# A change to a kernel

A Trainium2 kernel in raw Bass. Each change is traced through the code before it is run; then its result is given, and at the end why.

## The inputs

From the reference program:

~~~python
kernel_name = 'mk_adj_resnorm_d2_adj_r2_151f9c'
~~~

The reference program's inputs, by name, type and shape:

~~~text
x: float32 [64, 128, 128]
adj: float32 [64, 128, 128]
L0_gnn_W1: float32 [256, 128]
L0_gnn_b1: float32 [128]
L0_gnn_W2: float32 [128, 128]
L0_gnn_b2: float32 [128]
L0_gnn_gamma: float32 [128]
L0_gnn_beta: float32 [128]
L1_gnn_W_w: float32 [128, 128]
L1_gnn_W_b: float32 [128]
L1_gnn_a_w: float32 [256]
L1_gnn_a_b: float32 []
~~~

## The kernel

This version passes the check below. Lines that stand in the diff are not repeated here, as marked.

~~~python
from contextlib import ExitStack
from math import sqrt
import concourse.bass as bass
from concourse import mybir
def gnn_pair_kernel(nc, x, adj, W1, b1, W2, b2, gamma, beta, Ww, Wb, aw, ab, out):
    F32 = mybir.dt.float32
    ALU = mybir.AluOpType
    ACT = mybir.ActivationFunctionType
    B, S, H = x.shape
    K = W2.shape[0]
    EPS = 1e-5
    UNIT = 8
    UNITS = S // UNIT
    QUART = 4
    QUARTS = S // QUART
    QPU = UNIT // QUART
    HRING = 4
    YRING = 4
    GROUPS, GROUP = 4, 32
    LAST = S - 1
# ... lines 21 to 28 stand in the diff
            return ctx.enter_context(nc.sbuf_tensor(name, shape, F32))
        def ps(name, shape):
            return ctx.enter_context(nc.psum_tensor(name, shape, F32))
        def sem(name):
            return ctx.enter_context(nc.semaphore(name))
        w1a, w1b = sb("w1a", [H, K]), sb("w1b", [H, K])
        w2, w2T = sb("w2", [K, K]), sb("w2T", [K, K])
        b1c, b2col, gcol = sb("b1c", [K, 1]), sb("b2col", [K, 1]), sb("gcol", [K, 1])
        beta_rows = sb("beta_rows", [S, K])
        ww, wbc = sb("ww", [K, K]), sb("wbc", [K, 1])
        a1c, a2c, abc = sb("a1c", [K, 1]), sb("a2c", [K, 1]), sb("abc", [S, 1])
        ident, ones = sb("ident", [S, S]), sb("ones", [S, S])
        house, centre = sb("house", [K, K]), sb("centre", [K, K])
        basis, basis_half = sb("basis", [K, K]), sb("basis_half", [K, K])
        b2c, b2c_rep = sb("b2c", [K, 1]), sb("b2c_rep", [K, S])
        gdiag = sb("gdiag", [K, K])
        a1rep, a2rep, wbrep, a12 = sb("a1rep", [K, S]), sb("a2rep", [K, S]), sb("wbrep", [K, S]), sb("a12", [K, 1])
        w_pair = sb("w_pair", [K, K])
        w_back = sb("w_back", [K, K])
        v1row, v2row = sb("v1row", [S, K]), sb("v2row", [S, K])
        score_c = sb("score_c", [S, 1])
        bnorm = sb("bnorm", [S, 1])
# ... lines 51 to 58 stand in the diff
        h = sb("h", [K, HRING, UNIT, S])
# ... lines 60 to 81 stand in the diff
        s_setup_dve = sem("setup_vector_steps")
        s_ready = sem("setup_done")
        s_two, s_zero, s_part = sem("twos_preset"), sem("wz_zeroed"), sem("parts_marked")
        x_loaded, adj_loaded, xres_loaded, stored = (
            [sem(f"{n}_{p}") for p in range(2)] for n in ("x_loaded", "adj_loaded", "xres_loaded", "out_stored"))
        xT_ps_s, adjT_ps_s, adjT_sb_s = sem("xT_in_psum"), sem("adjT_in_psum"), sem("adjT_in_sbuf")
# ... lines 88 to 111 stand in the diff
        @block.sync
        def _(sp):
            for b in range(2):
                sp.dma_start(x_in[:, b, :], x[b]).then_inc(x_loaded[b], 16)
                sp.dma_start(adj_in[:, b, :], adj[b]).then_inc(adj_loaded[b], 16)
                if b == 0:
# ... lines 118 to 124 stand in the diff
                    sp.wait_ge(adjT_ps_s, t + 1)
# ... lines 126 to 137 stand in the diff
        @block.gpsimd
        def _(pool):
            nc.gpsimd.memset(ident[:], 0.0).then_inc(s_const, 1)
            nc.gpsimd.memset(house[:], -1.0 / (K - sqrt(K))).then_inc(s_const, 1)
            nc.gpsimd.memset(ones[:], 1.0).then_inc(s_const, 1)
            pool.wait_ge(s_const, 3)
            nc.gpsimd.affine_select(out=ident[:], in_=ident[:], compare_op=ALU.not_equal, fill=1.0, base=0,
                                    pattern=[[-1, S]], channel_multiplier=1).then_inc(s_const, 1)
            nc.gpsimd.affine_select(out=house[:], in_=house[:], compare_op=ALU.not_equal, fill=1.0 / sqrt(K),
                                    base=-(K - 1), pattern=[[0, K]], channel_multiplier=1).then_inc(s_const, 1)
            nc.gpsimd.memset(epsc[:], EPS).then_inc(s_const, 1)
            def pair_weights(t, p, early):
                pool.wait_ge(rstd_ready, t)
                pool.wait_ge(adjT_sb_s, t)
                if early >= 2:
                    pool.wait_ge(agg_done, (t - 1) * CHUNKS)
                else:
                    pool.wait_ge(s_zero, 1)
                if early >= 3:
                    pool.wait_ge(eT_ready, t - 2)
                flat = wz[:]
                columns = bass.AP(flat.tensor, flat.offset,
                                  [list(flat.ap[0]), [CHUNKS * GROUP, GROUPS], [GROUP + CHUNK, CHUNKS], [1, CHUNK]])
# ... lines 161 to 170 stand in the diff
                        nc.gpsimd.memset(wz[:], 0.0).then_inc(s_zero, 1)
                    if u == 0:
                        pool.wait_ge(ab_sb_s, t + 1)
                    if not (early == 0 and u < HRING):
                        pool.wait_ge(y_in_psum, t * QUARTS + (u - HRING + 1) * QPU)
                    shape = [K, QPU, GROUPS, S]
                    a_now = aT[:, p, :].rearrange("k (g r) -> k r g", g=GROUPS)[:, u * QPU:(u + 1) * QPU, :]
                    nc.gpsimd.tensor_tensor(
                        h[:, u % HRING].rearrange("k (r g) s -> k r g s", g=GROUPS),
                        bT[:, p, :].unsqueeze(1).unsqueeze(1).broadcast_to(shape),
                        a_now.unsqueeze(3).broadcast_to(shape), ALU.add).then_inc(u_ready, 1)
            run_slots(pool, slot)
        @block.scalar
        def _(act):
            def copy(dst, src):
                return nc.scalar.activation(dst, src, ACT.Copy)
            def prep_copies(b, early):
                act.wait_ge(adjT_ps_s, b + 1)
                if early >= 1:
                    act.wait_ge(ab_ps_s, b)
                copy(xT[:], prep_ps[:, 0, :])
                if early >= 2:
                    act.wait_ge(w_ready, b - 1)
                    act.wait_ge(adjS_ready, b - 1)
            def relu(t, u):
                act.wait_ge(u_ready, t * UNITS + u + 1)
                nc.scalar.activation(h[:, u % HRING], h[:, u % HRING], ACT.Relu).then_inc(h_ready, 1)
            col = lambda a: a.rearrange("(p o) -> p o", o=1)
            act.dma_start(b2col[:], col(b2)).then_inc(s_w, 16)
            act.dma_start(w2[:], W2[:, :]).then_inc(s_w, 16)
            act.dma_start(gcol[:], col(gamma)).then_inc(s_w, 16)
            act.dma_start(ww[:], Ww[:, :]).then_inc(s_w, 16)
            act.dma_start(wbc[:], col(Wb)).then_inc(s_w, 16)
            act.dma_start(a1c[:], col(aw[0:K])).then_inc(s_w, 16)
# ... lines 205 to 251 stand in the diff
                            if k == 0 and early == 0:
                                act.wait_ge(s_two, 2)
                            act.wait_ge(y_in_psum, t * QUARTS + k + 1)
                            copy(y[:, p, k * QUART:(k + 1) * QUART, 0:LAST],
                                 y_ps[k % YRING][:, :, 0:LAST]).then_inc(y_stored, 1)
            run_slots(act, slot)
        @block.vector
        def _(dve):
            def project(b, p):
                dve.wait_ge(ab_ps_s, b + 1)
                nc.vector.tensor_copy(aT[:, p, :], prep_ps[:, 2, :])
                nc.vector.tensor_scalar(bT[:, p, :], prep_ps[:, 3, :], b1c[:, 0:1], None, ALU.add).then_inc(ab_sb_s, 1)
            for p in range(2):
                nc.vector.memset(y[:, p, :, LAST:S], 2.0).then_inc(s_two, 1)
            nc.vector.memset(x1e[:], 1.0).then_inc(s_setup_dve, 1)
            dve.wait_ge(s_const, 6)
            nc.vector.reduce_sum(part[:], ident[:].rearrange("p (c s) -> p s c", s=CHUNK), axis=mybir.AxisListType.X).then_inc(s_part, 1)
            nc.vector.tensor_scalar(centre[:], ident[:], -1.0 / K, None, ALU.add).then_inc(s_setup_dve, 1)
            nc.vector.tensor_tensor(basis[:], house[:], ident[:], ALU.add).then_inc(s_setup_dve, 1)
            dve.wait_ge(s_w, 16 * 9)
            nc.vector.tensor_scalar(gdiag[:], ident[:], gcol[:, 0:1], None, ALU.mult).then_inc(s_setup_dve, 1)
            nc.vector.tensor_scalar(a1rep[:], ones[:], a1c[:, 0:1], None, ALU.mult).then_inc(s_setup_dve, 1)
            nc.vector.tensor_scalar(a2rep[:], ones[:], a2c[:, 0:1], None, ALU.mult).then_inc(s_setup_dve, 1)
            nc.vector.tensor_scalar(wbrep[:], ones[:], wbc[:, 0:1], None, ALU.mult).then_inc(s_setup_dve, 1)
            nc.vector.tensor_tensor(a12[:], a1c[:], a2c[:], ALU.add).then_inc(s_setup_dve, 1)
            dve.wait_ge(s_setup_pe, 5)
            dve.wait_ge(s_setup_dve, 8)
            nc.vector.tensor_copy(b2c[:], att_ps[:, 0:1]).then_inc(s_setup_dve, 1)
            nc.vector.tensor_copy(basis[:, LAST:S], att_ps[:, 0:1]).then_inc(s_setup_dve, 1)
            dve.wait_ge(s_setup_dve, 10)
            nc.vector.tensor_scalar(b2c_rep[:], ones[:], b2c[:, 0:1], None, ALU.mult).then_inc(s_setup_dve, 1)
            nc.vector.tensor_copy(basis_half[:, 0:LAST], basis[:, 0:LAST]).then_inc(s_setup_dve, 1)
            nc.vector.tensor_scalar(basis_half[:, LAST:S], basis[:, LAST:S], 0.5, None, ALU.mult).then_inc(s_setup_dve, 1)
# ... lines 285 to 292 stand in the diff
            nc.vector.tensor_copy(w_pair[:], agg_ps[:, 0:K]).then_inc(s_ready, 1)
# ... lines 294 to 389 stand in the diff
                            dve.wait_ge(y_stored, t * QUARTS + k + 1)
                        for n in range(e % 2 * 2, e % 2 * 2 + 2):
                            i = k * QUART + n
                            last = nc.vector.tensor_tensor_reduce(
                                out=squares[:, k % YRING, n, :], in0=y_ps[k % YRING][:, n, :], in1=y[:, p, i, :],
                                scale=1.0, scalar=0.0, op0=ALU.mult, op1=ALU.add, accum_out=q[:, p, i:i + 1])
                        if e % 2 == 1:
                            last.then_inc(q_done, 1)
            run_slots(dve, slot)
        @block.tensor
        def _(pe):
            def mm(dst, lhsT, rhs, start=True, stop=True):
                return nc.tensor.matmul(dst, lhsT, rhs, start=start, stop=stop)
            def prep_transposes(b, p, loads, later):
                pe.wait_ge(x_loaded[p], loads)
                if later:
                    pe.wait_ge(ab_sb_s, b)
                nc.tensor.transpose(prep_ps[:, 0, :], x_in[:, p, :], ident[:]).then_inc(xT_ps_s, 1)
                pe.wait_ge(adj_loaded[p], loads)
                nc.tensor.transpose(prep_ps[:, 1, :], adj_in[:, p, :], ident[:]).then_inc(adjT_ps_s, 1)
            def prep_products(b):
                pe.wait_ge(adjT_sb_s, b + 1)
                mm(prep_ps[:, 2, :], w1a[:], xT[:])
                mm(prep_ps[:, 3, :], w1b[:], xT[:]).then_inc(ab_ps_s, 1)
            pe.wait_ge(s_const, 6)
            prep_transposes(0, 0, 16, False)
            pe.wait_ge(s_w, 16 * 9)
            pe.wait_ge(s_setup_dve, 8)
            mm(att_ps[:, 0:1], centre[:], b2col[:]).then_inc(s_setup_pe, 1)
            nc.tensor.transpose(tail_ps[:, 0, :], w2[:], ident[:]).then_inc(s_setup_pe, 1)
            mm(tail_ps[:, 1, :], a1rep[:], ww[:]).then_inc(s_setup_pe, 1)
            mm(tail_ps[:, 2, :], a2rep[:], ww[:]).then_inc(s_setup_pe, 1)
            mm(tail_ps[:, 3, 0:1], wbrep[:], a12[:]).then_inc(s_setup_pe, 1)
            pe.wait_ge(s_w1, 16 * 3)
            prep_products(0)
            pe.wait_ge(s_setup_dve, 14)
            mm(att_ps[:, 1:2], b2c_rep[:], b2c[:]).then_inc(s_setup_pe, 1)
            mm(agg_ps[:, 0:K], w2T[:], basis[:]).then_inc(s_setup_pe, 1)
            mm(agg_ps[:, K:2 * K], basis_half[:], gdiag[:]).then_inc(s_setup_pe, 1)
            pe.wait_ge(s_ready, 6)
            def weighted_sums(b_parity, chunk):
                y_chunk = y[:, b_parity, chunk * CHUNK * GROUPS:(chunk + 1) * CHUNK * GROUPS, :].rearrange(
                    "j (r g) m -> j r g m", g=GROUPS)
                for g in range(GROUPS):
# ... lines 434 to 455 stand in the diff
                            if not (early == 0 and k < YRING):
                                pe.wait_ge(q_done, t * QUARTS + k - YRING + 1)
# ... lines 458 to 465 stand in the diff
                                pe.wait_ge(w_ready, t)
                                if early >= 2:
                                    pe.wait_ge(o_stored, t - 1)
                            weighted_sums(1 - p, chunk)
            run_slots(pe, slot)
_INS = ["x", "adj", "L0_gnn_W1", "L0_gnn_b1", "L0_gnn_W2", "L0_gnn_b2", "L0_gnn_gamma", "L0_gnn_beta",
        "L1_gnn_W_w", "L1_gnn_W_b", "L1_gnn_a_w", "L1_gnn_a_b"]
def kernel(**inputs):
    import numpy as _np
    import concourse.bacc as _bacc
    from concourse import mybir as _mybir
    from concourse.bass_utils import run_bass_kernel_spmd as _run
    nc = _bacc.Bacc("TRN2", target_bir_lowering=False, num_devices=1)
    arrays, args = {}, []
    for name in _INS:
        a = _np.ascontiguousarray(inputs[name])
        if a.ndim == 0:
            a = a.reshape(1, 1)
        arrays[f"in_{name}_dram"] = a
        args.append(nc.dram_tensor(f"in_{name}_dram", a.shape, _mybir.dt.from_np(a.dtype), kind="ExternalInput").ap())
    out = nc.dram_tensor("out_dram", inputs["x"].shape, _mybir.dt.float32, kind="ExternalOutput").ap()
    gnn_pair_kernel(nc, *args, out)
    r = _run(nc, [arrays], core_ids=[0])
    return r.results[0]["out_dram"]
~~~

## The check

Each version is built for the chip and then run in the instruction-level simulator with its race detector on. The run must end, and the outputs must be finite and agree with the reference within bounds. A version can fail by a data race, a semaphore race, a deadlock, NaN or inf, wrong values, a read of memory that it has not written, or a refusal by the build. The simulator fills memory that was never written with NaN and refuses most reads of bytes that still belong to an earlier tile.

## Change 1, to the kernel above

~~~diff
--- before.py
+++ after.py
@@ -21,8 +21,8 @@
     PEEL, LOOP_END = 4, B - 2
     CHUNK = 4
     CHUNKS = GROUP // CHUNK
-    POOL_WEIGHTS_UNIT = 6
-    BURST = {7: range(0, CHUNKS // 2), 13: range(CHUNKS // 2, CHUNKS)}
+    POOL_WEIGHTS_UNIT, POOL_RESIDUAL_UNIT = 5, 7
+    BURST = {7: range(0, CHUNKS // 2), UNITS - 1: range(CHUNKS // 2, CHUNKS)}
     ctx = ExitStack()
     with ctx:
         def sb(name, shape):
@@ -51,8 +51,9 @@
         epsc = sb("epsc", [S, 1])
         x_in, adj_in = sb("x_in", [S, 2, H]), sb("adj_in", [S, 2, S])
         x_res, adj_res = sb("x_res", [S, 2, H]), sb("adj_res", [S, 2, S])
-        adj_sum, x_beta = sb("adj_sum", [S, 1]), sb("x_beta", [S, H])
+        adj_sum, beta_part, x_beta = sb("adj_sum", [S, 1]), sb("beta_part", [S, H]), sb("x_beta", [S, H])
         sj, si, si_cols, s_terms = sb("sj", [S, 1]), sb("si", [S, 1]), sb("si_cols", [S, S]), sb("s_terms", [S, 2, K])
+        vsum, vmean = sb("vsum", [S, 2]), sb("vmean", [S, 2])
         xT = sb("xT", [H, S])
         adjT, adjS = sb("adjT", [S, 2, S]), sb("adjS", [S, 2, S])
         aT, bT = sb("aT", [K, 2, S]), sb("bT", [K, 2, S])
@@ -60,22 +61,25 @@
         y = sb("y", [S, 2, S, K])
         squares = ctx.enter_context(nc.sbuf_tensor("squares", [S, YRING, QUART, K], mybir.dt.bfloat16))
         q = sb("q", [S, 2, S])
-        v, sd = sb("v", [S, S]), sb("sd", [S, S])
+        ln_v = sb("ln_v", [S, S])
         rstd = sb("rstd", [S, S])
         wz = sb("wz", [S, GROUPS, CHUNKS, GROUP])
         part = sb("part", [S, CHUNK])
         o_sb, oT_sb = sb("o_sb", [S, K]), sb("oT_sb", [K, S])
-        x1p, x1e = sb("x1p", [S, K]), sb("x1e", [S, K + 1])
-        st1, mv1, sd1, rs1 = sb("st1", [S, 6]), sb("mv1", [S, 2]), sb("sd1", [S, 1]), sb("rs1", [S, 1])
-        ex, eT = sb("ex", [S, S]), sb("eT", [S, S])
-        rz, x2p = sb("rz", [S, 1]), sb("x2p", [S, K])
-        st2, mv2, sd2, rs2 = sb("st2", [S, 6]), sb("mv2", [S, 2]), sb("sd2", [S, 1]), sb("rs2", [S, 1])
+        x1e = sb("x1e", [S, K + 1])
+        st1, mv1, ln1, rs1 = sb("st1", [S, 6]), sb("mv1", [S, 2]), sb("ln1", [S, 1]), sb("rs1", [S, 1])
+        eT = sb("eT", [S, S])
+        rz = sb("rz", [S, 1])
+        st2, mv2, ln2, rs2 = sb("st2", [S, 6]), sb("mv2", [S, 2]), sb("ln2", [S, 1]), sb("rs2", [S, 1])
         x_out = sb("x_out", [S, K])
         y_ps = [ps(f"y_ps{n}", [S, QUART, K]) for n in range(YRING)]
         agg_ps = ps("agg_ps", [S, 512])
         prep_ps = ps("prep_ps", [S, 4, 128])
         tail_ps = ps("tail_ps", [S, 4, 128])
         att_ps = ps("att_ps", [S, 512])
+        v = tail_ps[:, 2, :]
+        x1p = ex = att_ps[:, 2 * K:3 * K]
+        x2p = att_ps[:, 3 * K:4 * K]
         s_w, s_w1 = sem("weights_loaded"), sem("first_layer_weights_loaded")
         s_const = sem("constants_built")
         s_setup_pe = sem("setup_products")
@@ -88,24 +92,24 @@
         ab_ps_s, ab_sb_s = sem("ab_in_psum"), sem("ab_in_sbuf")
         u_ready, h_ready = sem("preact_ready"), sem("h_ready")
         y_in_psum, y_stored, q_done = sem("y_in_psum"), sem("y_stored"), sem("q_done")
-        v_ready, sd_ready, rstd_ready, w_ready, adjS_ready = sem("v_ready"), sem("sd_ready"), sem("rstd_ready"), sem("w_ready"), sem("adjS_ready")
+        v_ready, ln_v_ready, rstd_ready, w_ready, adjS_ready = sem("v_ready"), sem("ln_v_ready"), sem("rstd_ready"), sem("w_ready"), sem("adjS_ready")
         agg_done, o_part, o_stored, oT_ps_s, oT_sb_s, f_ps_s = sem("agg_done"), sem("o_part"), sem("o_stored"), sem("oT_in_psum"), sem("oT_in_sbuf"), sem("f_in_psum")
-        x1p_ready, st1_ready, mv1_ready, sd1_ready, rs1_ready = sem("x1p_ready"), sem("st1_ready"), sem("mv1_ready"), sem("sd1_ready"), sem("rs1_ready")
+        x1p_ready, st1_ready, mv1_ready, ln1_ready, rs1_ready = sem("x1p_ready"), sem("st1_ready"), sem("mv1_ready"), sem("ln1_ready"), sem("rs1_ready")
         x1_ready, score_ps_s = sem("x1_ready"), sem("scores_in_psum")
         ex_ready, eT_ready, att_done = sem("exp_ready"), sem("eT_ready"), sem("attention_in_psum")
-        rz_ready, x2p_ready, st2_ready, mv2_ready, sd2_ready, rs2_ready = sem("rz_ready"), sem("x2p_ready"), sem("st2_ready"), sem("mv2_ready"), sem("sd2_ready"), sem("rs2_ready")
-        adj_sum_ready, x_beta_ready, sj_ready, si_sum_ready, si_ready = (
-            sem(n) for n in ("adj_sum_ready", "x_beta_ready", "sj_ready", "si_sum_ready", "si_ready"))
+        rz_ready, x2p_ready, st2_ready, mv2_ready, ln2_ready, rs2_ready = sem("rz_ready"), sem("x2p_ready"), sem("st2_ready"), sem("mv2_ready"), sem("ln2_ready"), sem("rs2_ready")
+        adj_sum_ready, beta_part_ready, x_beta_ready, sj_ready, si_ready, si_cols_ready = (
+            sem(n) for n in ("adj_sum_ready", "beta_part_ready", "x_beta_ready", "sj_ready", "si_ready", "si_cols_ready"))
         s_passed = sem("statistics_wait_passed")
         out_ready = sem("out_ready")
         def run_slots(engine, slot):
             for t in range(PEEL):
-                slot(t, t // 2, t % 2, True, True, t >= 1, t >= 2, t >= 3, t)
+                slot(t, t // 2, t % 2, True, True, t >= 1, t >= 2, t)
             with engine.Fori(PEEL // 2, LOOP_END // 2) as pair:
                 for p in range(2):
-                    slot(pair * 2 + p, pair, p, True, True, True, True, True, PEEL)
-            for t in range(LOOP_END, B + 3):
-                slot(t, t // 2, t % 2, t < B, t + 1 < B, t <= B, t <= B + 1, True, PEEL)
+                    slot(pair * 2 + p, pair, p, True, True, True, True, PEEL)
+            for t in range(LOOP_END, B + 2):
+                slot(t, t // 2, t % 2, t < B, t + 1 < B, t <= B, True, PEEL)
         def nth16(half, p, off):
             return (half + (p + off) // 2 + 1) * 16
         block = ctx.enter_context(nc.Block())
@@ -118,7 +122,7 @@
                     sp.dma_start(w1a[:], W1[0:H, :]).then_inc(s_w1, 16)
                     sp.dma_start(w1b[:], W1[H:2 * H, :]).then_inc(s_w1, 16)
                     sp.dma_start(b1c[:], b1.rearrange("(p o) -> p o", o=1)).then_inc(s_w1, 16)
-            def slot(t, half, p, pairs, prep, gather, tail, finish, early):
+            def slot(t, half, p, pairs, prep, gather, tail, early):
                 if pairs and not (isinstance(t, int) and t + 2 >= B):
                     sp.wait_ge(xT_ps_s, t + 1)
                     sp.dma_start(x_in[:, p, :], x[bass.ds(t + 2, 1)].rearrange("o s h -> (o s) h")).then_inc(x_loaded[p], 16)
@@ -126,12 +130,12 @@
                     sp.dma_start(adj_in[:, p, :], adj[bass.ds(t + 2, 1)].rearrange("o s h -> (o s) h")).then_inc(adj_loaded[p], 16)
                 if gather:
                     if early >= 3:
-                        sp.wait_ge(x1p_ready, t - 2)
+                        sp.wait_ge(x_beta_ready, t - 2)
                     sp.dma_start(x_res[:, 1 - p, :], x[bass.ds(t - 1, 1)].rearrange("o s h -> (o s) h")).then_inc(xres_loaded[1 - p], 16)
                     sp.dma_start(adj_res[:, 1 - p, :], adj[bass.ds(t - 1, 1)].rearrange("o s h -> (o s) h")).then_inc(xres_loaded[1 - p], 16)
-                if finish:
-                    sp.wait_ge(out_ready, t - 2)
-                    sp.dma_start(out[bass.ds(t - 3, 1)].rearrange("o s h -> (o s) h"), x_out[:]).then_inc(stored[1 - p], 16)
+                if tail:
+                    sp.wait_ge(out_ready, t - 1)
+                    sp.dma_start(out[bass.ds(t - 2, 1)].rearrange("o s h -> (o s) h"), x_out[:]).then_inc(stored[p], 16)
             run_slots(sp, slot)
             for p in range(2):
                 sp.wait_ge(stored[p], 16 * (B // 2))
@@ -161,10 +165,14 @@
                 nc.gpsimd.tensor_tensor(columns, adjT[:, 1 - p, :].rearrange("j (g c s) -> j g c s", g=GROUPS, s=CHUNK),
                                         rstd[:].rearrange("j (c s g) -> j g c s", g=GROUPS, s=CHUNK), ALU.mult).then_inc(w_ready, 1)
                 nc.gpsimd.tensor_copy(adjS[:, 1 - p, :], adjT[:, 1 - p, :]).then_inc(adjS_ready, 1)
-            def slot(t, half, p, pairs, prep, gather, tail, finish, early):
+            def slot(t, half, p, pairs, prep, gather, tail, early):
                 for u in range(UNITS):
                     if gather and u == POOL_WEIGHTS_UNIT:
                         pair_weights(t, p, early)
+                    if tail and u == POOL_RESIDUAL_UNIT:
+                        pool.wait_ge(beta_part_ready, t - 1)
+                        pool.wait_ge(xres_loaded[p], nth16(half, p, -2) * 2)
+                        nc.gpsimd.tensor_tensor(x_beta[:], beta_part[:], x_res[:, p, :], ALU.add).then_inc(x_beta_ready, 1)
                     if not pairs:
                         continue
                     if early == 0 and u == HRING:
@@ -205,47 +213,57 @@
             act.dma_start(a2c[:], col(aw[K:2 * K])).then_inc(s_w, 16)
             act.dma_start(abc[:], ab.broadcast_to([S, 1])).then_inc(s_w, 16)
             act.dma_start(beta_rows[:], beta.rearrange("(o k) -> o k", o=1).broadcast_to([S, K])).then_inc(s_w, 16)
+            nc.scalar.preload_act_table_set("natural_log_exp_and_others")
             prep_copies(0, 0)
             copy(adjT[:, 0, :], prep_ps[:, 1, :]).then_inc(adjT_sb_s, 1)
             for u in range(2):
                 relu(0, u)
-            def slot(t, half, p, pairs, prep, gather, tail, finish, early):
+            def slot(t, half, p, pairs, prep, gather, tail, early):
                 for u in range(UNITS):
-                    if gather and u == 2:
-                        act.wait_ge(v_ready, t)
-                        if early >= 2:
-                            act.wait_ge(rstd_ready, t - 1)
-                        nc.scalar.activation(sd[:], v[:], ACT.Sqrt, bias=epsc[:, 0:1], scale=1.0 / K).then_inc(sd_ready, 1)
-                    if finish and u == 6:
-                        act.wait_ge(mv2_ready, t - 2)
-                        if early >= 4:
-                            act.wait_ge(rs2_ready, t - 3)
-                        nc.scalar.activation(sd2[:], mv2[:, 1:2], ACT.Sqrt, bias=epsc[:, 0:1]).then_inc(sd2_ready, 1)
-                    if tail and u == 6:
-                        act.wait_ge(oT_ps_s, t - 1)
-                        if early >= 3:
-                            act.wait_ge(f_ps_s, t - 2)
-                        copy(oT_sb[:], tail_ps[:, 0, :]).then_inc(oT_sb_s, 1)
-                    if prep and u == 7:
-                        prep_copies(t + 1, early + 1)
-                        copy(adjT[:, 1 - p, :], prep_ps[:, 1, :]).then_inc(adjT_sb_s, 1)
-                    if tail and u == 10:
-                        act.wait_ge(mv1_ready, t - 1)
-                        if early >= 3:
-                            act.wait_ge(rs1_ready, t - 2)
-                        nc.scalar.activation(sd1[:], mv1[:, 1:2], ACT.Sqrt, bias=epsc[:, 0:1]).then_inc(sd1_ready, 1)
-                    if tail and u == 14:
-                        act.wait_ge(score_ps_s, t - 1)
-                        if early >= 3:
-                            act.wait_ge(eT_ready, t - 2)
-                        act.wait_ge(sj_ready, t - 1)
-                        nc.scalar.activation(ex[:], tail_ps[:, 3, :], ACT.Exp, bias=sj[:, 0:1]).then_inc(ex_ready, 1)
                     if pairs:
                         ahead = u + 2
                         if ahead < UNITS:
                             relu(t, ahead)
                         elif prep:
                             relu(t + 1, ahead - UNITS)
+                    if gather and u == 0:
+                        act.wait_ge(v_ready, t)
+                        nc.scalar.activation(ln_v[:], v, ACT.Ln, bias=epsc[:, 0:1], scale=1.0 / K).then_inc(ln_v_ready, 1)
+                        act.wait_ge(ln_v_ready, t)
+                        if early >= 2:
+                            act.wait_ge(w_ready, t - 1)
+                        nc.scalar.activation(rstd[:], ln_v[:], ACT.Exp, scale=-0.5).then_inc(rstd_ready, 1)
+                    if tail and u == 2:
+                        act.wait_ge(adj_sum_ready, t - 1)
+                        if early >= 3:
+                            act.wait_ge(x_beta_ready, t - 2)
+                        nc.scalar.activation(beta_part[:], beta_rows[:], ACT.Identity, scale=adj_sum[:, 0:1]).then_inc(beta_part_ready, 1)
+                    if tail and u == 3:
+                        act.wait_ge(oT_ps_s, t - 1)
+                        if early >= 3:
+                            act.wait_ge(f_ps_s, t - 2)
+                        copy(oT_sb[:], tail_ps[:, 0, :]).then_inc(oT_sb_s, 1)
+                    if tail and u == 6:
+                        act.wait_ge(mv1_ready, t - 1)
+                        nc.scalar.activation(ln1[:], mv1[:, 1:2], ACT.Ln, bias=epsc[:, 0:1]).then_inc(ln1_ready, 1)
+                        act.wait_ge(ln1_ready, t - 1)
+                        nc.scalar.activation(rs1[:], ln1[:], ACT.Exp, scale=-0.5).then_inc(rs1_ready, 1)
+                    if prep and u == 7:
+                        prep_copies(t + 1, early + 1)
+                        copy(adjT[:, 1 - p, :], prep_ps[:, 1, :]).then_inc(adjT_sb_s, 1)
+                    if tail and u == 8:
+                        act.wait_ge(si_ready, t - 1)
+                        nc.scalar.activation(si_cols[:], ones[:], ACT.Identity, scale=si[:, 0:1]).then_inc(si_cols_ready, 1)
+                    if tail and u == 10:
+                        act.wait_ge(score_ps_s, t - 1)
+                        act.wait_ge(sj_ready, t - 1)
+                        nc.scalar.activation(ex, tail_ps[:, 3, :], ACT.Exp, bias=sj[:, 0:1]).then_inc(ex_ready, 1)
+                    if tail and u == 14:
+                        act.wait_ge(mv2_ready, t - 1)
+                        nc.scalar.activation(ln2[:], mv2[:, 1:2], ACT.Ln, bias=epsc[:, 0:1]).then_inc(ln2_ready, 1)
+                        act.wait_ge(ln2_ready, t - 1)
+                        nc.scalar.activation(rs2[:], ln2[:], ACT.Exp, scale=-0.5).then_inc(rs2_ready, 1)
+                    if pairs:
                         for k in range(u * QPU, (u + 1) * QPU):
                             if k == 0 and early >= 2:
                                 act.wait_ge(agg_done, (t - 1) * CHUNKS)
@@ -285,8 +303,12 @@
             nc.vector.tensor_copy(w2T[:], tail_ps[:, 0, :]).then_inc(s_setup_dve, 1)
             dve.wait_ge(s_w1, 16 * 3)
             project(0, 0)
-            nc.vector.tensor_copy(v1row[:], tail_ps[:, 1, :]).then_inc(s_ready, 1)
-            nc.vector.tensor_copy(v2row[:], tail_ps[:, 2, :]).then_inc(s_ready, 1)
+            nc.vector.reduce_sum(vsum[:], tail_ps[:, 1:3, :], axis=mybir.AxisListType.X).then_inc(s_setup_dve, 1)
+            dve.wait_ge(s_setup_dve, 15)
+            nc.vector.tensor_scalar(vmean[:], vsum[:], 1.0 / K, None, ALU.mult).then_inc(s_setup_dve, 1)
+            dve.wait_ge(s_setup_dve, 16)
+            nc.vector.tensor_scalar(v1row[:], tail_ps[:, 1, :], vmean[:, 0:1], None, ALU.subtract).then_inc(s_ready, 1)
+            nc.vector.tensor_scalar(v2row[:], tail_ps[:, 2, :], vmean[:, 1:2], None, ALU.subtract).then_inc(s_ready, 1)
             nc.vector.tensor_tensor(score_c[:], tail_ps[:, 3, 0:1], abc[:], ALU.add).then_inc(s_ready, 1)
             dve.wait_ge(s_setup_pe, 8)
             nc.vector.tensor_copy(bnorm[:], att_ps[:, 1:2]).then_inc(s_ready, 1)
@@ -294,96 +316,76 @@
             nc.vector.tensor_copy(w_back[:], agg_ps[:, K:2 * K]).then_inc(s_ready, 1)
             dve.wait_ge(s_ready, 6)
             dve.wait_ge(s_part, 1)
-            def slot(t, half, p, pairs, prep, gather, tail, finish, early):
+            def slot(t, half, p, pairs, prep, gather, tail, early):
                 for u, e in ((u, e) for u in range(UNITS) for e in range(2 * QPU)):
                     if gather and (u, e) == (0, 0):
                         dve.wait_ge(q_done, t * QUARTS)
                         if early >= 2:
-                            dve.wait_ge(sd_ready, t - 1)
-                        nc.vector.tensor_scalar(v[:], q[:, 1 - p, :], bnorm[:, 0:1], 0.0, ALU.add, ALU.max).then_inc(v_ready, 1)
-                    if finish and (u, e) == (4, 2):
-                        dve.wait_ge(att_done, t - 2)
-                        nc.vector.reciprocal(rz[:], att_ps[:, K:K + 1]).then_inc(rz_ready, 1)
-                    if finish and (u, e) == (4, 3):
-                        dve.wait_ge(rz_ready, t - 2)
-                        nc.vector.scalar_tensor_tensor(out=x2p[:], in0=att_ps[:, 0:K], scalar=rz[:, 0:1], in1=x1e[:, 0:K],
-                                                       op0=ALU.mult, op1=ALU.add).then_inc(x2p_ready, 1)
-                    if finish and (u, e) == (5, 0):
-                        dve.wait_ge(x2p_ready, t - 2)
-                        nc.vector.bn_stats(st2[:], x2p[:]).then_inc(st2_ready, 1)
-                    if finish and (u, e) == (5, 1):
-                        dve.wait_ge(st2_ready, t - 2)
-                        dve.sem_inc(s_passed, 1)
-                        nc.vector.bn_aggr(mv2[:], st2[:]).then_inc(mv2_ready, 1)
-                    if gather and (u, e) == (2, 0):
-                        dve.wait_ge(sd_ready, t)
-                        if early >= 2:
-                            dve.wait_ge(w_ready, t - 1)
-                        nc.vector.reciprocal(rstd[:], sd[:]).then_inc(rstd_ready, 1)
-                    if finish and (u, e) == (7, 2):
-                        dve.wait_ge(sd2_ready, t - 2)
-                        nc.vector.reciprocal(rs2[:], sd2[:]).then_inc(rs2_ready, 1)
-                    if finish and (u, e) == (8, 0):
-                        dve.wait_ge(rs2_ready, t - 2)
-                        if early >= 4:
-                            dve.wait_ge(stored[p], nth16(half, p, -4))
-                        nc.vector.tensor_scalar(x_out[:], x2p[:], mv2[:, 0:1], rs2[:, 0:1], ALU.subtract, ALU.mult).then_inc(out_ready, 1)
-                    if tail and (u, e) == (3, 0):
+                            dve.wait_ge(ln_v_ready, t - 1)
+                        nc.vector.tensor_scalar(v, q[:, 1 - p, :], bnorm[:, 0:1], 0.0, ALU.add, ALU.max).then_inc(v_ready, 1)
+                    if tail and (u, e) == (0, 1):
+                        dve.wait_ge(xres_loaded[p], nth16(half, p, -2) * 2)
+                        if early >= 3:
+                            dve.wait_ge(beta_part_ready, t - 2)
+                        nc.vector.reduce_sum(adj_sum[:], adj_res[:, p, :], axis=mybir.AxisListType.X).then_inc(adj_sum_ready, 1)
+                    if tail and (u, e) == (1, 0):
                         dve.wait_ge(agg_done, (t - 1) * CHUNKS)
                         if early >= 3:
                             dve.wait_ge(oT_ps_s, t - 2)
                         nc.vector.tensor_scalar(o_sb[:], agg_ps[:, 0:K], part[:, 0:1], None, ALU.mult).then_inc(o_part, 1)
-                    if tail and u == 3 and 1 <= e < CHUNK:
+                    if tail and u == 1 and 1 <= e < CHUNK:
                         dve.wait_ge(o_part, (t - 2) * (CHUNK - 1) + e)
                         nc.vector.scalar_tensor_tensor(out=o_sb[:], in0=agg_ps[:, e * K:(e + 1) * K], scalar=part[:, e:e + 1],
                                                        in1=o_sb[:], op0=ALU.mult, op1=ALU.add).then_inc(
                                                            o_stored if e == CHUNK - 1 else o_part, 1)
-                    if tail and (u, e) == (8, 0):
-                        dve.wait_ge(xres_loaded[p], nth16(half, p, -2) * 2)
-                        nc.vector.reduce_sum(adj_sum[:], adj_res[:, p, :], axis=mybir.AxisListType.X).then_inc(adj_sum_ready, 1)
-                    if tail and (u, e) == (8, 1):
-                        dve.wait_ge(adj_sum_ready, t - 1)
-                        nc.vector.scalar_tensor_tensor(out=x_beta[:], in0=beta_rows[:], scalar=adj_sum[:, 0:1], in1=x_res[:, p, :],
-                                                       op0=ALU.mult, op1=ALU.add).then_inc(x_beta_ready, 1)
-                    if tail and (u, e) == (8, 1):
+                    if tail and (u, e) == (5, 0):
                         dve.wait_ge(x_beta_ready, t - 1)
                         dve.wait_ge(f_ps_s, t - 1)
-                        nc.vector.tensor_tensor(x1p[:], tail_ps[:, 1, :], x_beta[:], ALU.add).then_inc(x1p_ready, 1)
-                    if tail and (u, e) == (8, 2):
+                        nc.vector.tensor_tensor(x1p, tail_ps[:, 1, :], x_beta[:], ALU.add).then_inc(x1p_ready, 1)
+                    if tail and (u, e) == (5, 1):
                         dve.wait_ge(x1p_ready, t - 1)
-                        nc.vector.bn_stats(st1[:], x1p[:]).then_inc(st1_ready, 1)
-                    if tail and (u, e) == (8, 3):
+                        nc.vector.bn_stats(st1[:], x1p).then_inc(st1_ready, 1)
+                    if tail and (u, e) == (5, 2):
                         dve.wait_ge(st1_ready, t - 1)
                         dve.sem_inc(s_passed, 1)
                         nc.vector.bn_aggr(mv1[:], st1[:]).then_inc(mv1_ready, 1)
-                    if prep and (u, e) == (8, 0):
+                    if tail and (u, e) == (7, 0):
+                        dve.wait_ge(rs1_ready, t - 1)
+                        nc.vector.tensor_scalar(x1e[:, 0:K], x1p, mv1[:, 0:1], rs1[:, 0:1], ALU.subtract, ALU.mult).then_inc(x1_ready, 1)
+                    if tail and (u, e) == (7, 1):
+                        nc.vector.tensor_tensor_reduce(out=s_terms[:, 1, :], in0=x1p, in1=v1row[:], scale=rs1[:, 0:1], scalar=0.0,
+                                                       op0=ALU.mult, op1=ALU.add, accum_out=si[:, 0:1]).then_inc(si_ready, 1)
+                    if tail and (u, e) == (7, 2):
+                        nc.vector.tensor_tensor_reduce(out=s_terms[:, 0, :], in0=x1p, in1=v2row[:], scale=rs1[:, 0:1], scalar=score_c[:, 0:1],
+                                                       op0=ALU.mult, op1=ALU.add, accum_out=sj[:, 0:1]).then_inc(sj_ready, 1)
+                    if prep and (u, e) == (9, 0):
                         if early >= 1:
                             dve.wait_ge(u_ready, t * UNITS)
                         project(t + 1, 1 - p)
-                    if tail and (u, e) == (10, 2):
-                        dve.wait_ge(sd1_ready, t - 1)
-                        nc.vector.reciprocal(rs1[:], sd1[:]).then_inc(rs1_ready, 1)
-                    if tail and (u, e) == (10, 3):
-                        dve.wait_ge(rs1_ready, t - 1)
-                        nc.vector.tensor_scalar(x1e[:, 0:K], x1p[:], mv1[:, 0:1], rs1[:, 0:1], ALU.subtract, ALU.mult).then_inc(x1_ready, 1)
                     if tail and (u, e) == (11, 0):
-                        dve.wait_ge(x1_ready, t - 1)
-                        nc.vector.tensor_tensor_reduce(out=s_terms[:, 1, :], in0=x1e[:, 0:K], in1=v1row[:], scale=1.0, scalar=0.0,
-                                                       op0=ALU.mult, op1=ALU.add, accum_out=si[:, 0:1]).then_inc(si_sum_ready, 1)
-                    if tail and (u, e) == (11, 1):
-                        dve.wait_ge(si_sum_ready, t - 1)
-                        if early >= 3:
-                            dve.wait_ge(ex_ready, t - 2)
-                        nc.vector.tensor_scalar(si_cols[:], ones[:], si[:, 0:1], None, ALU.mult).then_inc(si_ready, 1)
-                    if tail and (u, e) == (12, 0):
-                        if early >= 3:
-                            dve.wait_ge(ex_ready, t - 2)
-                        nc.vector.tensor_tensor_reduce(out=s_terms[:, 0, :], in0=x1e[:, 0:K], in1=v2row[:], scale=1.0, scalar=score_c[:, 0:1],
-                                                       op0=ALU.mult, op1=ALU.add, accum_out=sj[:, 0:1]).then_inc(sj_ready, 1)
-                    if tail and (u, e) == (14, 2):
                         dve.wait_ge(ex_ready, t - 1)
                         dve.wait_ge(adjS_ready, t - 1)
-                        nc.vector.tensor_tensor(eT[:], ex[:], adjS[:, p, :], ALU.mult).then_inc(eT_ready, 1)
+                        nc.vector.tensor_tensor(eT[:], ex, adjS[:, p, :], ALU.mult).then_inc(eT_ready, 1)
+                    if tail and (u, e) == (13, 0):
+                        dve.wait_ge(att_done, t - 1)
+                        nc.vector.reciprocal(rz[:], att_ps[:, K:K + 1]).then_inc(rz_ready, 1)
+                    if tail and (u, e) == (13, 1):
+                        dve.wait_ge(rz_ready, t - 1)
+                        dve.wait_ge(x1_ready, t - 1)
+                        nc.vector.scalar_tensor_tensor(out=x2p, in0=att_ps[:, 0:K], scalar=rz[:, 0:1], in1=x1e[:, 0:K],
+                                                       op0=ALU.mult, op1=ALU.add).then_inc(x2p_ready, 1)
+                    if tail and (u, e) == (13, 2):
+                        dve.wait_ge(x2p_ready, t - 1)
+                        nc.vector.bn_stats(st2[:], x2p).then_inc(st2_ready, 1)
+                    if tail and (u, e) == (13, 3):
+                        dve.wait_ge(st2_ready, t - 1)
+                        dve.sem_inc(s_passed, 1)
+                        nc.vector.bn_aggr(mv2[:], st2[:]).then_inc(mv2_ready, 1)
+                    if tail and (u, e) == (15, 0):
+                        dve.wait_ge(rs2_ready, t - 1)
+                        if early >= 3:
+                            dve.wait_ge(stored[1 - p], nth16(half, p, -3))
+                        nc.vector.tensor_scalar(x_out[:], x2p, mv2[:, 0:1], rs2[:, 0:1], ALU.subtract, ALU.mult).then_inc(out_ready, 1)
                     if pairs:
                         k = u * QPU + e // 2
                         if e % 2 == 0:
@@ -434,22 +436,25 @@
                     last = nc.tensor.matmul(agg_ps[g * GROUP:(g + 1) * GROUP, :], wz[:, g, chunk, :], y_chunk[:, :, g, :],
                                             start=(chunk == 0), stop=(chunk == CHUNKS - 1), tile_position=(0, g * GROUP))
                 last.then_inc(agg_done, 1)
-            def slot(t, half, p, pairs, prep, gather, tail, finish, early):
+            def slot(t, half, p, pairs, prep, gather, tail, early):
                 for u in range(UNITS):
-                    if finish and u == 0:
-                        pe.wait_ge(eT_ready, t - 2)
-                        mm(att_ps[:, 0:K + 1], eT[:], x1e[:]).then_inc(att_done, 1)
-                    if tail and u == 5:
+                    if tail and u == 2:
                         pe.wait_ge(o_stored, t - 1)
                         nc.tensor.transpose(tail_ps[:, 0, :], o_sb[:], ident[:]).then_inc(oT_ps_s, 1)
-                    if prep and u == 6:
-                        prep_transposes(t + 1, 1 - p, nth16(half, p, 1), True)
-                    if tail and u == 7:
+                    if tail and u == 4:
                         pe.wait_ge(oT_sb_s, t - 1)
                         mm(tail_ps[:, 1, :], oT_sb[:], w_back[:]).then_inc(f_ps_s, 1)
-                    if tail and u == 13:
-                        pe.wait_ge(si_ready, t - 1)
+                    if prep and u == 5:
+                        prep_transposes(t + 1, 1 - p, nth16(half, p, 1), True)
+                    if prep and u == 8:
+                        prep_products(t + 1)
+                    if tail and u == 9:
+                        pe.wait_ge(si_cols_ready, t - 1)
                         nc.tensor.transpose(tail_ps[:, 3, :], si_cols[:], ident[:]).then_inc(score_ps_s, 1)
+                    if tail and u == 12:
+                        pe.wait_ge(eT_ready, t - 1)
+                        pe.wait_ge(x1_ready, t - 1)
+                        mm(att_ps[:, 0:K + 1], eT[:], x1e[:]).then_inc(att_done, 1)
                     if pairs:
                         pe.wait_ge(h_ready, t * UNITS + u + 1)
                         for k in range(u * QPU, (u + 1) * QPU):
@@ -458,8 +463,6 @@
                             for n in range(QUART):
                                 last = mm(y_ps[k % YRING][:, n, :], h[:, u % HRING, (k % QPU) * QUART + n, :], w_pair[:])
                             last.then_inc(y_in_psum, 1)
-                    if prep and u == 7:
-                        prep_products(t + 1)
                     if gather and u in BURST:
                         for chunk in BURST[u]:
                             if chunk == 0:
~~~

### Trace

1. Hunks in order.
- Constants: weights at pool unit 5, a residual at unit 7, second burst at unit 15.
- Buffers: `beta_part`, `vsum`, `vmean`, `ln_v`, `ln1`, `ln2` appear. `v` moves into `tail_ps[:, 2, :]`, `x1p` and `ex` share `att_ps[:, 2K:3K]`, `x2p` is `att_ps[:, 3K:4K]`.
- Semaphores: `sd*` become `ln*`; `beta_part_ready` and `si_cols_ready` are added, `si_sum_ready` goes.
- `run_slots`: the finish stage folds into tail; the last slot is B+1.
- SP: x_res reload waits `x_beta_ready`; the store moves to slot t for batch t-2.
- Pool: adds `x_beta`. ACT: Ln/Exp for rsqrt, `beta_part`, `si_cols`. DVE setup: centred `v1row`, `v2row`; the slot body is rescheduled. PE: tail steps move to units 2, 4, 9, 12; prep to 5 and 8.

2. Setup counts. `s_setup_dve` reaches 8 at `a12`, 10 after the basis copy, 13 after `basis_half`, 14 at `w2T`. The new `vsum` makes 15 and `vmean` 16, matching `wait_ge(s_setup_dve, 15)` and `16`. PE still waits 14 and then writes att and agg, while DVE reads tail and prep: different banks. `s_ready` still reaches 6.

3. Does the new score algebra hold? Old: sum((x1p-m)*rs1*v1). New: rs1*sum(x1p*(v1-mean(v1))). Since sum(m*(v1-mean)) is 0 and sum(m*v1)=m*K*mean, the two are equal. The scale pointer `rs1[:, 0:1]` and scalar `score_c` are both fp32, as VectorE's two pointer scalars must be. Whether the builder takes a pointer for `scale` is not printed.

4. Operand legality. The Trainium skill's PSUM page allows VectorE one PSUM tensor input. `x1p` takes tail plus SBUF `x_beta`; the dots take `x1p` plus SBUF `v1row`/`v2row`; `eT` takes `ex` plus SBUF `adjS`; `x2p` takes att plus SBUF `x1e`. No instruction has two. All PSUM writes are fp32. Slices end at 4K, which is 512 with K = S = 128 (basis uses `LAST:S` with K columns), one bank.

5. att bank in slot t. DVE writes `x1p` at (5,0) and reads it last at (7,2), incrementing `sj_ready`. ACT writes `ex` over it only after `wait_ge(sj_ready, t - 1)`. DVE reads `ex` after `ex_ready`; PE writes att after `eT_ready`; DVE touches att again after `att_done`. `x2p` is read at (15,0) by DVE itself, and the next PE write waits for a later `eT_ready`. The bank has one user at a time.

6. tail bank, ordinary slot. DVE writes `v` at (0,0); the last ACT read, Exp of tail 3, was covered by `ex_ready` at (11,0) of slot t-1. ACT Ln reads `v`. May PE's transpose into `tail_ps[:, 0, :]` at unit 2 overlap Ln? PE waits `o_stored`, which follows DVE's wait on `y_stored` for k=0; ACT issues that copy after Ln at u==0, and ACT is strict FIFO. Ordered.

7. tail bank at t=B. pairs is False, gather and tail True. DVE has `v`, `adj_sum`, four `o_sb` operations, `o_stored`; none waits for ACT's Ln of this slot (`agg_done` (B-1)*CHUNKS, `oT_ps_s` and `beta_part_ready` are older). So PE's transpose and Ln share the bank with no semaphore between them. The bytes differ (columns 0-127 against 256-383). In time, Ln starts at `v_ready`, ACT being idle, and costs roughly 300 ns by the ScalarE page's pointer-bias figure plus 0.833 ns an element; PE must wait five more DVE instructions, four of them chained by semaphore through `o_part`. An actual overlap is very unlikely, but a bank-level order checker could object. This stays open as a risk.

8. ACT-only chains. `ln1`: Ln, wait `ln1_ready`, Exp. Rewriting `ln1` next slot follows `mv1_ready`, which follows DVE's wait for the older `rs1_ready`. `ln2` likewise through `rs2_ready`. `ln_v` is rewritten after `v_ready` t, which follows `y_stored` increments issued after the former Exp. `rstd` waits `w_ready` t-1 against the pool's read. `v` is rewritten only after `ln_v_ready` t-1.

9. Residual chain. `adj_sum` waits `beta_part_ready` t-2; `beta_part` waits `x_beta_ready` t-2; pool overwrites `x_beta` after `beta_part_ready` t-1, which follows DVE's previous `x1p` read. SP reloads `x_res[1-p]` and `adj_res[1-p]` after `x_beta_ready` t-2, which is the read made in slot t-1. At t=2, `nth16(1,0,-2)*2` is 32, two loads of 16; correct.

10. Scores and `x1e`. `si` is rewritten after `ex_ready` was waited for in slot t-1, and ACT read `si` before that. `si_cols` is rewritten after `score_ps_s`. `x1e` is rewritten after `att_done`; PE waits `x1_ready`. `eT` is rewritten after `att_done`. `adjS[1-p]` is protected by `eT_ready` t-2.

11. Stores. At t=3, `nth16(1,1,-3)` is 16 on `stored[0]`, slot 2's store; at t=4, `nth16(2,0,-3)` is 16 on `stored[1]`, slot 3's. Slots 2 to B+1 give B stores, 16*(B/2) on each parity.

12. Can the new positions deadlock? ACT u2 needs DVE (0,1). ACT u3 needs PE u2, which needs DVE (1,3), which needs `y_stored` only to k=2, ACT u1. PE u4 needs ACT u3. DVE (5,0) needs pool u7, which needs y of unit 3 at most and `beta_part`. ACT u6 needs DVE (5,2), after k=10 from ACT u5. ACT u7 needs PE u5 and pool u5; PE u8 needs ACT u7. ACT u8 needs DVE (7,1), after k=14 from ACT u7. PE u9, ACT u10, DVE 11, PE u12, DVE 13, ACT u14, DVE 15 run forward. No back edge. Slots B and B+1 skip y and keep this order.

13. Burst at unit 15: the next slot's first y copy waits `agg_done` (t-1)*CHUNKS, satisfied at the end of the former slot. `wz` is rewritten after the same count. `prep_products` after ACT u7 and `project` at (9,0) keep the prep bank serial.

14. Tables: Ln and Exp share `natural_log_exp_and_others`; Copy, Relu and Identity are fillers by the ScalarE page. `epsc` precedes `v_ready` through DVE's wait `s_const` 6. Ln's argument is at least EPS, so finite.

15. Weighing. The riskiest new access is `v` in the tail bank at slot B, apart by bytes and by time but closed by no line there; in other slots `y_stored` closes it. `ex` over `x1p` is closed by `wait_ge(sj_ready, t - 1)`. The forecast is a pass, with a bank conflict as the main alternative and a refusal of the pointer scale behind it.

Verdict before the run: it passes the check (chance of passing: 66 in 100).

### Result

The version failed with a data race.

~~~text
PsumBankConflict: PSUM bank conflict (core 0): PE WRITE(tail_ps) and the earlier Activation READ(tail_ps) both use PSUM bank 6, partitions 0-31, and nothing orders them: the earlier instruction is Activation instruction #3832 and engine PE is only synchronized with Activation instructions through #3831.
Prior Instruction I-1797 : ACT Activation wait:S[v_ready]>=64 out=[dt.float32@ln_v_set:[[128, 128], [1, 128]]] in=[dt.float32@tail_ps_set+256:[[512, 128], [1, 128]], dt.float32@epsc_set:[[1, 128], [1, 1]], 0.0078125, 0] func=ActivationFunctionType.Ln  update:S[ln_v_ready]++1
Current Instruction I-5706 :  PE Matmult wait:S[o_stored]>=63 out=[dt.float32@tail_ps_set:[[512, 128], [1, 128]]] in=[dt.float32@ident_set:[[128, 128], [1, 128]], dt.float32@o_sb_set:[[128, 128], [1, 128]]] start_tensor_calc=True stop_tensor_calc=True is_transpose=True tile_size=(128, 128) tile_position=(0, 0)  update:S[oT_in_psum]++1
~~~

## Trying a fix

Step 7 found this: `v_ready`>=64 and `o_stored`>=63 put Activation #3832's Ln and PE's transpose in slot B = 64, sharing bank 6. PE is synchronized only through #3831. Moving `v` into `tail_ps` set it off; PE must wait for that slot's `ln_v_ready`.

~~~diff
--- before.py
+++ after.py
@@ -440,4 +440,6 @@
                 for u in range(UNITS):
                     if tail and u == 2:
+                        if gather:
+                            pe.wait_ge(ln_v_ready, t)
                         pe.wait_ge(o_stored, t - 1)
                         nc.tensor.transpose(tail_ps[:, 0, :], o_sb[:], ident[:]).then_inc(oT_ps_s, 1)
~~~

`ln_v_ready` reaches t when slot t's Ln completes, so PE's transpose follows the read. Slot B + 1 has no Ln, and its PE is already past slot B's wait. Ln needs earlier q work and `v`, and in slots with `pairs` also the pool's unit 2, through the relu ahead of it in ACT's queue; none of these waits for PE's unit 2, so no cycle appears. ACT's increments are serial, so the count is safe. The remaining tail and att accesses have semaphore chains; a hidden second fault, in left-out lines or in the values, is the main risk. Chance of passing: 86 in 100.

The patched version passed the check.

The pass confirms the order. It is a cure: PE waits for the completion of slot B's `Ln` on `v`. Other slots with `tail` and `gather` were already ordered, so only slot B gives up a possible overlap. The forecast's "Slot B + 1 has no Ln" is false: `tail` still runs the `Ln` into `ln1` and `ln2`; the one on `v` is absent. The patched version was not run on a chip.

## Why change 1 failed

The rule: two engines using one PSUM bank and 32-partition quadrant need an order, disjoint columns or not. It stands in the Trainium skill's PSUM page. Before the change `v` was the SBUF buffer `sb("v", [S, S])`, which kept its read out of the bank. On a chip, simultaneous access would raise `PSUM_COLLISION` and can spoil the data; DVE's semaphore-chained `o_sb` steps make overlap unlikely in time.

The trace in hindsight. Step 7 had the right slot, pair and bank. It then weighed the fault by durations, "An actual overlap is very unlikely", and left it open; step 15 ranked it below a pass although nothing closed it. The assumption left unchecked was that distance in time could stand for an order. The PSUM page's rule is to guard by bank and quadrant, not by address, so the open pair was already a fault. `slot(t, t // 2, t % 2, t < B, ...)` removes the y copies in slot B, and the DVE lines up to `o_stored` contain no wait on `ln_v_ready, t`.

Step 6's closure was sound for slots with `pairs`, as step 7 itself noticed. Step 3 left the pointer `scale=rs1[:, 0:1]` open; the build took it, and the patched version keeps it. Its words that both pointer scalars must be fp32 are stricter than the rule: they must share a dtype, and here that dtype is fp32. Step 12 has a wrong count: DVE's (1,3) comes after its wait at (1,2), which with `k = u * QPU + e // 2` is for k=3 and not "only to k=2"; ACT copies k=3 in u1 as well, so the step's order still holds.

To carry over. When a buffer moves into a PSUM bank that another engine uses, find a semaphore path for each pair of accesses by two engines to one quadrant of that bank, in the peeled last slots too, where skipped work takes its waits with it; disjoint columns and a long gap in time are not an order.
